# A change to a kernel

A Trainium2 kernel in raw Bass. Each change is traced through the code before it is run; then its result is given, and at the end why.

## The inputs

The reference program's inputs, by name, type and shape:

~~~text
x: float32 [4, 256, 128]
ctx_768: float32 [4, 512, 96]
g_xattn: float32 [1]
g_ffn: float32 [1]
L0_xattn_Wq: float32 [128, 128]
L0_xattn_bq: float32 [128]
L0_xattn_Wk: float32 [96, 128]
L0_xattn_bk: float32 [128]
L0_xattn_Wv: float32 [96, 128]
L0_xattn_bv: float32 [128]
L0_ffn_norm1_w: float32 [128]
L0_ffn_norm2_w: float32 [128]
L0_ffn_wq: float32 [128, 128]
L0_ffn_wk: float32 [128, 128]
L0_ffn_wv: float32 [128, 128]
L0_ffn_wo: float32 [128, 128]
L0_ffn_router_w: float32 [128, 8]
L0_ffn_sh_gate: float32 [128, 256]
L0_ffn_sh_up: float32 [128, 256]
L0_ffn_sh_down: float32 [256, 128]
L0_ffn_e_gate: float32 [8, 128, 256]
L0_ffn_e_up: float32 [8, 128, 256]
L0_ffn_e_down: float32 [8, 256, 128]
~~~

## The kernel

This version passes the check below.

~~~python
from contextlib import ExitStack
import concourse.bass as bass
from concourse import mybir
ALU = mybir.AluOpType
ACT = mybir.ActivationFunctionType
AX_X = mybir.AxisListType.X
F32 = mybir.dt.float32
F32R = mybir.dt.float32r
P = 128
LN_EPS = 1e-5
RMS_EPS = 1e-6
NSTACK = 3
LAG = 13
PV_LAG = LAG + 2
C_LAG = PV_LAG + 16
A_FROM = 9
A_PER_X = 4
M_FROM = 56
M_EVERY = 1
T_FROM = 80
T_EVERY = 2
NEARLY = 3
WARM = 12
NSPLIT = 3
NRAW = 3
def bank_uses(pairs):
    place = {}
    for banks, uses in pairs:
        for n, use in enumerate(uses):
            place[use] = (banks[n % len(banks)], n // len(banks))
    return place
def flamingo_block(nc, x_tiles, ctx_T, attn_w, ffn_w, expert_w, out, NB, L):
    D = x_tiles.shape[2]
    DC, _, LK = ctx_T.shape
    NEXP, _, EW = expert_w.shape
    NE = NEXP - 1
    FF = EW // 3
    NT = NB * L // P
    TB = L // P
    KC = LK // P
    DH = 8
    NH = D // DH
    NG = NH // 2
    NQ = NH // 4
    SCALE_X = float(D) ** -0.5
    SCALE_H = float(DH) ** -0.5
    NHEADS = NB * NH
    HALF = NB * L // 2
    scratch = nc.dram_tensor("split_scratch", [NB, 2, 2, 2, DH, NG, L], F32, kind="Internal").ap()
    SLOTS_X = NT + 5
    misc_at = {}
    for b in range(NB):
        misc_at.setdefault(16 * b + 9, []).append(("mT0", b))
        misc_at.setdefault(16 * b + 17, []).append(("mT1", b))
        steps = [(0, "uT"), (2, "cT"), (4, "wo"), (5, "square"), (7, "h2"), (8, "h2T"), (10, "router")]
        if b % 2:
            steps += [(11, "route_exp1"), (12, "route_top"), (14, "route_exp2"), (15, "route_weights")]
        for off, step in steps:
            misc_at.setdefault(16 * b + C_LAG + off, []).append((step, b))
    SLOTS_A = max(misc_at) + 1
    items = ([(e, 0) for e in range(NEARLY)] + [(e, h) for e in range(NEARLY, NEXP) for h in range(2)]
             + [(e, 1) for e in range(NEARLY)])
    NI = len(items)
    load_of = [0]
    for n in range(1, NI):
        load_of.append(load_of[-1] + (items[n][0] != items[n - 1][0]))
    NLOAD = load_of[-1] + 1
    expert_of = {load: e for load, (e, h) in zip(load_of, items)}
    last_item_of = {load: n for n, load in enumerate(load_of)}
    thirds = [(n, k) for n in range(NI) for k in range(3)] + [(NI, 2)]
    order = [("x", i) for i in range(A_FROM)]
    a = 0
    for i in range(A_FROM, SLOTS_X):
        order += [("x", i)] + [("a", a + j) for j in range(A_PER_X)]
        a += A_PER_X
    early = 0
    for i in range(a, SLOTS_A):
        order.append(("a", i))
        due = M_FROM <= i < T_FROM and (i - M_FROM) % M_EVERY == 0 or i >= T_FROM and (i - T_FROM) % T_EVERY == 0
        if due and early < 3 * NEARLY:
            order.append(("m", early))
            early += 1
    NTANH = -(-early // 3)
    order += [("m", i) for i in range(early, len(thirds))]
    def use_before(n, b):
        return order.index(("m", 3 * (n + 1) + 2)) < order.index(("a", 16 * b + C_LAG + 4))
    pair_uses = {"turn": [("xnT", 0)], "proj": [("k", 0), ("v", 0), ("q", 0)], "sum": [], "misc": []}
    for stage, i in order:
        if stage == "x":
            if i < NT:
                pair_uses["sum"].append(("s", i))
            if 0 <= i - 2 < NT:
                pair_uses["misc"].append(("o", i - 2))
            b = i // 2 + 1
            if i < NT and b < NB:
                if i % 2 == 0:
                    pair_uses["proj"] += [("k", b), ("v", b)]
                else:
                    pair_uses["turn"].append(("xnT", b))
                    pair_uses["proj"].append(("q", b))
            if 0 <= i - 1 < NT:
                pair_uses["turn"].append(("pT", i - 1))
            if i >= 5 and i % 2 == 1 and (i - 5) // 2 < NB:
                pair_uses["turn"].append(("hT", (i - 5) // 2))
            if i >= 6 and i % 2 == 0 and (i - 6) // 2 < NB:
                pair_uses["proj"] += [("qk2", (i - 6) // 2), ("v2", (i - 6) // 2)]
        if stage == "a":
            if i < NHEADS:
                pair_uses["turn"].append(("max", i))
            if 0 <= i - LAG < NHEADS:
                pair_uses["proj"].append(("exp", i - LAG))
            if 0 <= i - PV_LAG < NHEADS and (i - PV_LAG) % 4 == 0:
                pair_uses["sum"].append(("pv", (i - PV_LAG) // 4))
            for step, b in misc_at.get(i, []):
                if step == "uT":
                    pair_uses["misc"] += [("uT", b, 0), ("uT", b, 1)]
                elif step in ("mT0", "mT1"):
                    pair_uses["misc"].append(("mT", b, int(step[2])))
                elif step in ("cT", "wo", "h2T", "router"):
                    pair_uses["misc"].append((step, b))
        if stage == "m":
            n, k = thirds[i]
            if k < 2:
                pair_uses["turn"].append(("gate", n, k))
                pair_uses["proj"].append(("up", n, k))
            elif n >= 1:
                pair_uses["sum"].append(("down", n - 1))
    place = bank_uses([((0, 1), pair_uses["turn"]), ((2, 3), pair_uses["proj"]),
                       ((4, 5), pair_uses["sum"]), ((6, 7), pair_uses["misc"])])
    with ExitStack() as ctx:
        def sb(name, shape, dt=F32):
            return ctx.enter_context(nc.sbuf_tensor(name, shape, dt))
        def sem(name):
            return ctx.enter_context(nc.semaphore(name))
        banks = [ctx.enter_context(nc.psum_tensor(f"bank{i}", [P, 512], F32)) for i in range(8)]
        filled = [sem(f"filled{i}") for i in range(8)]
        emptied = [sem(f"emptied{i}") for i in range(8)]
        ident = sb("ident", [P, P])
        tg = sb("tg", [P, 2])
        warm = sb("warm", [P, 512], F32R)
        attn_s = sb("attn_s", [P, 4 * D + 4])
        Wk_s, Wv_s, Wq_s, bv_row = (attn_s[:, i * D:(i + 1) * D] for i in range(4))
        bk_s, bq_s = attn_s[:, 4 * D:4 * D + 1], attn_s[:, 4 * D + 1:4 * D + 2]
        gates = attn_s[:, 4 * D + 2:4 * D + 4]
        ffn_s = sb("ffn_s", [P, 4 * D + NE + 2])
        wqk = ffn_s[:, 0:2 * D].rearrange("k (i m) -> k i m", i=2)
        wv_s, wo_s = ffn_s[:, 2 * D:3 * D], ffn_s[:, 3 * D:4 * D]
        router_s = ffn_s[:, 4 * D:4 * D + NE]
        n1_s, n2_s = ffn_s[:, 4 * D + NE:4 * D + NE + 1], ffn_s[:, 4 * D + NE + 1:4 * D + NE + 2]
        router_pad = sb("router_pad", [D, P])
        xs = sb("xs", [P, NT, D])
        x1 = sb("x1", [P, NT, D])
        y = sb("y", [P, NT, D])
        ctxT = sb("ctxT", [DC, NB, LK])
        kT = sb("kT", [D, NB, LK])
        vx = sb("vx", [P, NB * KC, D])
        qT = sb("qT", [D, NB, L])
        xnT = sb("xnT", [D, NB, L])
        probs = sb("probs", [P, 2, LK])
        probsT = sb("probsT", [P, 2, KC, P])
        bn6 = sb("bn6", [P, 2, NT, 6])
        mv = sb("mv", [P, 2, NT, 2])
        small = sb("small", [P, 12, NT])
        neg_half = sb("neg_half", [P, 2, TB])
        ms2 = sb("ms2", [P, NT])
        split = sb("split", [P, 2, 2, 2, L], F32R)
        vh = sb("vh", [P, NT, NH, 32])
        q_st = sb("q_st", [P, NSTACK, NG, L], F32R)
        k_st = sb("k_st", [P, NSTACK, NH, L], F32R)
        mxs = sb("mxs", [P, NB, TB, NH])
        negmT = sb("negmT", [NH // 2, 2, L], F32R)
        ep = sb("ep", [P, 3, TB, L])
        u = probsT[:].rearrange("p n c t -> p (n c t)").rearrange("p (g s) -> p g s", g=NQ)
        rden = sb("rden", [P, TB, NH])
        cn = sb("cn", [P, TB, NH, DH])
        cT = sb("cT", [D, L])
        h2 = sb("h2", [P, TB, D])
        h2T = probs[:].rearrange("p n s -> p (n s)").rearrange("p (b s) -> p b s", b=NB)
        h2hi, h2lo = sb("h2hi", [D, NB * L], F32R), sb("h2lo", [D, NB * L], F32R)
        rt = sb("rt", [P, 12, NT, NE])
        rs = sb("rs", [P, 12, NT])
        widx = sb("widx", [P, NE])
        cw = sb("cw", [P, NT, NE])
        raw = sb("raw", [P, NRAW, 3, FF])
        whi, wlo = sb("whi", [D, NSPLIT, 2, FF], F32R), sb("wlo", [D, NSPLIT, 2, FF], F32R)
        silu = kT[:].rearrange("p b t -> p (b t)").rearrange("p (n f t) -> p n f t", n=2, f=2)
        act_t = vx[:].rearrange("p a d -> p (a d)").rearrange("p (n f t) -> p n f t", n=2, f=2)
        ld_x = [sem(f"ld_x{i}") for i in range(2)]
        ld_ctx = [sem(f"ld_ctx{i}") for i in range(2)]
        ld_attn, ld_ffn = sem("ld_attn"), sem("ld_ffn")
        ld_raw = [sem(f"ld_raw{e}") for e in range(NRAW)]
        pads_copied = sem("pads_copied")
        scratch_written = [sem(f"scratch_written{b}") for b in range(NB)]
        stacked = [sem(f"stacked{b}") for b in range(NB)]
        m_placed = [sem(f"m_placed{i}") for i in range(2 * NB)]
        out_stored = sem("out_stored")
        pool_step, dve_step = sem("pool_step"), sem("dve_step")
        ident_ready, tg_ready, xb_ready = sem("ident_ready"), sem("tg_ready"), sem("xb_ready")
        router_ready, vh_ready, zeros_ready, pick_ready = sem("router_ready"), sem("vh_ready"), sem("zeros_ready"), sem("pick_ready")
        m_rows_zero = sem("m_rows_zero")
        xn_ready, hs_ready, hi_ready = sem("xn_ready"), sem("hs_ready"), sem("hi_ready")
        nb_ready = sem("nb_ready")
        norm1_in, norm1_out, norm2_in, norm2_out, norm3_out = (
            sem("norm1_in"), sem("norm1_out"), sem("norm2_in"), sem("norm2_out"), sem("norm3_out"))
        ms2_ready, h2_ready, h2s_ready, w_split = sem("ms2_ready"), sem("h2_ready"), sem("h2s_ready"), sem("w_split")
        tanh_ready, warm_ready = sem("tanh_ready"), sem("warm_ready")
        pv_heads, route_in, route_exp = sem("pv_heads"), sem("route_in"), sem("route_exp")
        def b_of(use):
            return banks[place[use][0]]
        def may_fill(eng, use):
            bank, before = place[use]
            if before:
                eng.wait_ge(emptied[bank], before)
        def full(use):
            return filled[place[use][0]]
        def is_full(eng, use):
            bank, before = place[use]
            eng.wait_ge(filled[bank], before + 1)
        def free(use):
            return emptied[place[use][0]]
        def is_read(eng, use):
            bank, before = place[use]
            eng.wait_ge(emptied[bank], before + 1)
        def pv_done(eng, n):
            if n % 4 == 3:
                is_full(eng, ("pv", n // 4))
            else:
                eng.wait_ge(pv_heads, 3 * (n // 4) + n % 4 + 1)
        block = ctx.enter_context(nc.Block())
        def load_raw(sp, w):
            sp.dma_start(raw[:, w % NRAW].rearrange("p k f -> p (k f)"),
                         expert_w[expert_of[w]]).then_inc(ld_raw[w % NRAW], 16)
        def stack(sp, b):
            s = b % NSTACK
            is_read(sp, ("qk2", b))
            for qk in range(2):
                for part in range(2):
                    sp.dma_start(scratch[b, qk, :, part].rearrange("p d g s -> p (d g) s"),
                                 split[:, b % 2, part, qk, :].bitcast(F32)).then_inc(scratch_written[b], 16)
            sp.wait_ge(scratch_written[b], 64)
            if b == 0:
                sp.wait_ge(zeros_ready, 1)
                sp.wait_ge(pick_ready, 1)
            elif b >= NSTACK:
                sp.wait_ge(m_rows_zero, b - NSTACK + 1)
            for p in range(2):
                for a in range(2):
                    r = 32 * p + 16 * a
                    q_src = scratch[b, 0, p, a].rearrange("d g s -> d (g s)").unsqueeze(0).broadcast_to([2, DH, NG * L])
                    sp.dma_start(q_st[r:r + 16, s].rearrange("r g s -> r (g s)").bitcast(F32),
                                 q_src).then_inc(stacked[b], 16)
                    k_src = scratch[b, 1, p].rearrange("c d g s -> (c d) g s")
                    sp.dma_start(k_st[r:r + 16, s, p::2, :].bitcast(F32), k_src).then_inc(stacked[b], 16)
        def place_m(sp, b, half):
            is_read(sp, ("mT", b, half))
            is_read(sp, ("max", NH * b + 8 * half + 7))
            i, r = 2 * b + half, 64 + 8 * half
            src = negmT[:, i % 2, :].bitcast(F32).unsqueeze(1).broadcast_to([NH // 2, NG // 2, L])
            sp.dma_start(q_st[r:r + 8, b % NSTACK, 4 * half:4 * half + 4, :].bitcast(F32), src).then_inc(m_placed[i], 16)
        @block.sync
        def _(sp):
            sp.dma_start(ctxT[:, 0:1], ctx_T[:, 0:1]).then_inc(ld_ctx[0], 16)
            sp.dma_start(attn_s[:], attn_w).then_inc(ld_attn, 16)
            sp.dma_start(xs[:, 0:4], x_tiles[:, 0:4]).then_inc(ld_x[0], 16)
            sp.dma_start(xs[:, 4:8], x_tiles[:, 4:8]).then_inc(ld_x[1], 16)
            sp.dma_start(ctxT[:, 1:4], ctx_T[:, 1:4]).then_inc(ld_ctx[1], 16)
            sp.dma_start(ffn_s[:], ffn_w).then_inc(ld_ffn, 16)
            for e in range(NRAW):
                load_raw(sp, e)
            sp.wait_ge(zeros_ready, 1)
            sp.wait_ge(pick_ready, 1)
            k_words, q_words = k_st[:].bitcast(F32), q_st[:].bitcast(F32)
            for s in range(1, NSTACK):
                sp.dma_start(k_words[0:32, s, 1::2], k_words[0:32, 0, 1::2]).then_inc(pads_copied, 16)
                sp.dma_start(k_words[32:64, s, 0::2], k_words[32:64, 0, 0::2]).then_inc(pads_copied, 16)
                sp.dma_start(k_words[64:P, s], k_words[64:P, 0]).then_inc(pads_copied, 16)
                sp.dma_start(q_words[64:P, s], q_words[64:P, 0]).then_inc(pads_copied, 16)
            sp.wait_ge(pads_copied, 64 * (NSTACK - 1))
            stack(sp, 0)
            stack(sp, 1)
            place_m(sp, 0, 0)
            stack(sp, 2)
            place_m(sp, 0, 1)
            place_m(sp, 1, 0)
            stack(sp, 3)
            for i in range(3, 8):
                place_m(sp, i // 2, i % 2)
            for w in range(NRAW, NLOAD):
                is_full(sp, ("down", last_item_of[w - NRAW]))
                load_raw(sp, w)
            for h in range(2):
                is_read(sp, ("down", max(n for n, it in enumerate(items) if it[1] == h)))
                sp.dma_start(out[:, h * 4:h * 4 + 4], x1[:, h * 4:h * 4 + 4]).then_inc(out_stored, 16)
            sp.wait_ge(out_stored, 32)
        @block.gpsimd
        def _(pool):
            done = [0]
            def step(ins):
                done[0] += 1
                ins.then_inc(pool_step, 1)
                pool.wait_ge(pool_step, done[0])
            step(nc.gpsimd.memset(ident[:], 0.0))
            nc.gpsimd.affine_select(out=ident[:], in_=ident[:], compare_op=ALU.not_equal, fill=1.0, base=0,
                                    pattern=[[-1, P]], channel_multiplier=1).then_inc(ident_ready, 1)
            step(nc.gpsimd.memset(neg_half[:], -0.5))
            nc.gpsimd.memset(router_pad[:], 0.0).then_inc(pool_step, 1)
            for i in range(NE):
                last = nc.gpsimd.memset(widx[:, i:i + 1], float(NE - i))
            last.then_inc(pool_step, 1)
            done[0] += 2
            pool.wait_ge(ident_ready, 1)
            k_words = k_st[:, 0].bitcast(F32)
            pool.wait_ge(pool_step, done[0])
            step(nc.gpsimd.memset(k_words[0:32, 1::2], 0.0))
            step(nc.gpsimd.memset(k_words[32:64, 0::2], 0.0))
            nc.gpsimd.memset(q_st[64:P, 0].bitcast(F32), 0.0).then_inc(zeros_ready, 1)
            pool.wait_ge(zeros_ready, 1)
            def norm1(b):
                ts = slice(b * TB, (b + 1) * TB)
                pool.wait_ge(norm1_in, b + 1)
                nc.gpsimd.tensor_tensor(small[:, 8, ts], small[:, 0, ts], neg_half[:, 0], ALU.pow).then_inc(norm1_out, 1)
            def norm2(b):
                ts = slice(b * TB, (b + 1) * TB)
                pool.wait_ge(norm2_in, b + 1)
                nc.gpsimd.tensor_tensor(small[:, 5:7, ts], small[:, 3:5, ts], neg_half[:], ALU.pow).then_inc(norm2_out, 1)
            def norm3(b):
                ts = slice(b * TB, (b + 1) * TB)
                pool.wait_ge(ms2_ready, TB * (b + 1))
                step(nc.gpsimd.tensor_scalar(small[:, 7, ts], ms2[:, ts], RMS_EPS, None, ALU.add))
                nc.gpsimd.tensor_tensor(small[:, 11, ts], small[:, 7, ts], neg_half[:, 0], ALU.pow).then_inc(norm3_out, 1)
            for b in range(NB):
                norm1(b)
            pool.wait_ge(ld_attn, 16)
            pool.wait_ge(tg_ready, 1)
            step(nc.gpsimd.tensor_scalar(bv_row, bv_row, tg[:, 0:1], None, ALU.mult))
            for b in range(NB):
                pool.wait_ge(ld_x[b // 2], 16)
                pool.wait_ge(xn_ready, b + 1)
                xb = xs[:, b * TB:(b + 1) * TB, :]
                nc.gpsimd.tensor_tensor(xb, xb, bv_row.unsqueeze(1).broadcast_to([P, TB, D]),
                                        ALU.add).then_inc(xb_ready, 1)
            pool.wait_ge(ld_ffn, 16)
            pool.wait_ge(pool_step, done[0])
            nc.gpsimd.tensor_copy(router_pad[:, 0:NE], router_s).then_inc(router_ready, 1)
            step(nc.gpsimd.memset(vh[:, 0:4], 0.0))
            step(nc.gpsimd.memset(vh[:, 4:8], 0.0))
            nc.gpsimd.memset(vh[:, :, :, DH:DH + 1], 1.0).then_inc(vh_ready, 1)
            def split_weights(w):
                pool.wait_ge(ld_raw[w % NRAW], 16 * (w // NRAW + 1))
                if w >= NSPLIT:
                    is_full(pool, ("up", last_item_of[w - NSPLIT], 1))
                step(nc.gpsimd.tensor_copy(whi[:, w % NSPLIT], raw[:, w % NRAW, 0:2]))
                nc.gpsimd.tensor_tensor(wlo[:, w % NSPLIT], raw[:, w % NRAW, 0:2], whi[:, w % NSPLIT].bitcast(F32),
                                        ALU.subtract).then_inc(w_split, 1)
            norm2(0)
            split_weights(0)
            norm2(1)
            split_weights(1)
            norm2(2)
            norm2(3)
            split_weights(2)
            def split_h2(b):
                is_read(pool, ("h2T", b))
                step(nc.gpsimd.tensor_copy(h2hi[:, b * L:(b + 1) * L], h2T[:, b, :]))
                nc.gpsimd.tensor_tensor(h2lo[:, b * L:(b + 1) * L], h2T[:, b, :],
                                        h2hi[:, b * L:(b + 1) * L].bitcast(F32), ALU.subtract).then_inc(h2s_ready, 1)
            for b in range(NB - NSTACK):
                is_read(pool, ("exp", NH * (b + 1) - 1))
                pool.wait_ge(w_split, NSPLIT)
                nc.gpsimd.memset(q_st[64:96, b % NSTACK].bitcast(F32), 0.0).then_inc(m_rows_zero, 1)
                pool.wait_ge(m_rows_zero, b + 1)
            ahead = NSPLIT
            for b in range(NB):
                norm3(b)
                split_h2(b)
                while ahead < NLOAD and (b == NB - 1 or use_before(last_item_of[ahead - NSPLIT], b + 1)):
                    split_weights(ahead)
                    ahead += 1
        @block.scalar
        def _(act):
            act.wait_ge(ld_attn, 16)
            nc.scalar.activation(tg[:], gates, ACT.Tanh).then_inc(tg_ready, 1)
            def kv(b):
                is_full(act, ("k", b))
                nc.scalar.activation(kT[:, b, :], b_of(("k", b))[:], ACT.Identity,
                                     bias=bk_s).then_inc(free(("k", b)), 1)
                is_full(act, ("v", b))
                nc.scalar.copy(vx[:, b * KC:(b + 1) * KC, :].rearrange("p c d -> p (c d)"),
                               b_of(("v", b))[:]).then_inc(free(("v", b)), 1)
            act.wait_ge(ident_ready, 1)
            pick = ident[64:P, 64:64 + NH].unsqueeze(2).broadcast_to([64, NH, L])
            kv(0)
            nc.scalar.copy(k_st[64:P, 0, :, :], pick).then_inc(pick_ready, 1)
            def x_slot(slot):
                i = slot
                if i < NT:
                    act.wait_ge(nb_ready, i + 1)
                    if i >= 2:
                        is_full(act, ("pT", i - 2))
                    nc.scalar.activation(probs[:, i % 2, :], b_of(("s", i))[:], ACT.Exp, bias=small[:, 1, i:i + 1],
                                         scale=SCALE_X, accum_out=small[:, 2, i:i + 1]).then_inc(free(("s", i)), 1)
                    if i % 2 == 0 and i // 2 + 1 < NB:
                        kv(i // 2 + 1)
                i = slot - 1
                if 0 <= i < NT:
                    is_full(act, ("pT", i))
                    if i >= 2:
                        is_full(act, ("o", i - 2))
                    nc.scalar.copy(probsT[:, i % 2].rearrange("p c t -> p (c t)"),
                                   b_of(("pT", i))[:]).then_inc(free(("pT", i)), 1)
                if slot >= 5 and slot % 2 == 1 and (slot - 5) // 2 < NB:
                    b = (slot - 5) // 2
                    is_full(act, ("hT", b))
                    if b == 0:
                        act.wait_ge(ld_ffn, 16)
                    nc.scalar.activation(xnT[:, b, :], b_of(("hT", b))[:, 0:L], ACT.Copy,
                                         scale=n1_s).then_inc(free(("hT", b)), 1)
                if slot >= 6 and slot % 2 == 0 and (slot - 6) // 2 < NB:
                    b = (slot - 6) // 2
                    is_full(act, ("qk2", b))
                    if b >= 2:
                        act.wait_ge(scratch_written[b - 2], 64)
                    nc.scalar.copy(split[:, b % 2, 0].rearrange("p q s -> p (q s)"),
                                   b_of(("qk2", b))[:]).then_inc(hi_ready, 1)
                    is_full(act, ("v2", b))
                    if b == 0:
                        act.wait_ge(vh_ready, 1)
                    nc.scalar.copy(vh[:, b * TB:(b + 1) * TB, :, 0:DH],
                                   b_of(("v2", b))[:, 0:TB * D].rearrange("p (t h d) -> p t h d", t=TB, h=NH)
                                   ).then_inc(free(("v2", b)), 1)
            def misc(step, b):
                if step in ("mT0", "mT1"):
                    half = int(step[2])
                    i, use = 2 * b + half, ("mT", b, half)
                    is_full(act, use)
                    if i >= 2:
                        act.wait_ge(m_placed[i - 2], 16)
                    nc.scalar.mul(negmT[:, i % 2, :], b_of(use)[0:NH // 2, 0:L], -1.0).then_inc(free(use), 1)
                if step == "cT":
                    is_full(act, ("cT", b))
                    nc.scalar.copy(cT[:], b_of(("cT", b))[:, 0:L]).then_inc(free(("cT", b)), 1)
                if step == "square":
                    is_read(act, ("wo", b))
                    if b >= 1:
                        is_full(act, ("h2T", b - 1))
                    for j in range(TB):
                        i = b * TB + j
                        last = nc.scalar.activation(h2[:, j, :], y[:, i, :], ACT.Square, scale=float(D) ** -0.5,
                                                    accum_out=ms2[:, i:i + 1])
                        last.then_inc(ms2_ready, 1)
                if step == "h2T":
                    is_full(act, ("h2T", b))
                    nc.scalar.activation(h2T[:, b, :], b_of(("h2T", b))[:, 0:L], ACT.Copy,
                                         scale=n2_s).then_inc(free(("h2T", b)), 1)
                ts = slice(4 * (b // 2), 4 * (b // 2) + 4)
                if step == "route_exp1":
                    act.wait_ge(route_in, 2 * (b // 2) + 1)
                    nc.scalar.activation(rt[:, 3, ts, :], rt[:, 2, ts, :], ACT.Exp).then_inc(route_exp, 1)
                if step == "route_exp2":
                    act.wait_ge(route_in, 2 * (b // 2) + 2)
                    nc.scalar.activation(rs[:, 7, ts], rs[:, 6, ts], ACT.Exp).then_inc(route_exp, 1)
            def a_slot(slot):
                n = slot - LAG
                if 0 <= n < NHEADS:
                    is_full(act, ("exp", n))
                    if n >= 3:
                        pv_done(act, n - 3)
                    nc.scalar.activation(ep[:, n % 3].rearrange("p t s -> p (t s)"), b_of(("exp", n))[:],
                                         ACT.Exp, scale=SCALE_H).then_inc(free(("exp", n)), 1)
                n = slot - PV_LAG - 1
                if 0 <= n < NHEADS and n % 4 == 3:
                    g = n // 4
                    is_full(act, ("pv", g))
                    if g >= NQ:
                        is_full(act, ("uT", g // NQ - 1, 1))
                    nc.scalar.copy(u[:, g % NQ, :], b_of(("pv", g))[:, 0:L]).then_inc(free(("pv", g)), 1)
                for step, b in misc_at.get(slot, []):
                    misc(step, b)
            def m_third(n, k):
                if k == 2:
                    return
                is_full(act, ("gate", n, k))
                if n >= 2:
                    is_read(act, ("up", n - 2, k))
                if n < NTANH:
                    nc.scalar.activation(silu[:, n % 2, k, :], b_of(("gate", n, k))[:], ACT.Tanh,
                                         scale=0.5).then_inc(tanh_ready, 1)
                else:
                    nc.scalar.activation(silu[:, n % 2, k, :], b_of(("gate", n, k))[:],
                                         ACT.Silu).then_inc(free(("gate", n, k)), 1)
            for stage, i in order:
                if stage == "x":
                    x_slot(i)
                elif stage == "a":
                    a_slot(i)
                else:
                    m_third(*thirds[i])
        @block.vector
        def _(dve):
            done = [0]
            def step(ins):
                done[0] += 1
                ins.then_inc(dve_step, 1)
                dve.wait_ge(dve_step, done[0])
            def norm_stats(k, b, src):
                for i in range(b * TB, (b + 1) * TB):
                    last = nc.vector.bn_stats(bn6[:, k, i, :], src[:, i, :])
                    last.then_inc(dve_step, 1)
                done[0] += TB
                dve.wait_ge(dve_step, done[0])
                for i in range(b * TB, (b + 1) * TB):
                    last = nc.vector.bn_aggr(mv[:, k, i, :], bn6[:, k, i, :])
                    last.then_inc(dve_step, 1)
                done[0] += TB
                dve.wait_ge(dve_step, done[0])
            def first_stats(b):
                dve.wait_ge(ld_x[b // 2], 16)
                norm_stats(0, b, xs)
                ts = slice(b * TB, (b + 1) * TB)
                nc.vector.tensor_scalar(small[:, 0, ts], mv[:, 0, ts, 1], LN_EPS, None, ALU.add).then_inc(norm1_in, 1)
            def first_norm(b):
                dve.wait_ge(norm1_out, b + 1)
                for i in range(b * TB, (b + 1) * TB):
                    last = nc.vector.tensor_scalar(y[:, i, :], xs[:, i, :], mv[:, 0, i, 0:1], small[:, 8, i:i + 1],
                                                   ALU.subtract, ALU.mult)
                last.then_inc(xn_ready, 1)
            def xn_turn(b):
                is_full(dve, ("xnT", b))
                nc.vector.tensor_copy(xnT[:, b, :], b_of(("xnT", b))[:, 0:L]).then_inc(free(("xnT", b)), 1)
            def q_bias(b):
                if b == 0:
                    dve.wait_ge(ld_attn, 16)
                is_full(dve, ("q", b))
                nc.vector.tensor_scalar(qT[:, b, :], b_of(("q", b))[:, 0:L], bq_s, None,
                                        ALU.add).then_inc(free(("q", b)), 1)
            nc.vector.memset(warm[:].bitcast(F32), 0.0).then_inc(warm_ready, 1)
            first_stats(0)
            first_stats(1)
            first_norm(0)
            xn_turn(0)
            first_norm(1)
            q_bias(0)
            def second_stats(b):
                ts = slice(b * TB, (b + 1) * TB)
                norm_stats(1, b, x1)
                step(nc.vector.tensor_scalar(small[:, 3, ts], mv[:, 1, ts, 1], LN_EPS, None, ALU.add))
                step(nc.vector.reciprocal(small[:, 0, ts], small[:, 3, ts]))
                step(nc.vector.tensor_tensor(small[:, 4, ts], mv[:, 1, ts, 1], small[:, 0, ts], ALU.mult))
                nc.vector.tensor_scalar(small[:, 4, ts], small[:, 4, ts], RMS_EPS, None, ALU.add).then_inc(norm2_in, 1)
            def second_norm(b):
                dve.wait_ge(norm2_out, b + 1)
                for i in range(b * TB, (b + 1) * TB):
                    last = nc.vector.tensor_scalar(y[:, i, :], x1[:, i, :], mv[:, 1, i, 0:1], small[:, 5, i:i + 1],
                                                   ALU.subtract, ALU.mult)
                    last.then_inc(dve_step, 1)
                done[0] += TB
                dve.wait_ge(dve_step, done[0])
                for i in range(b * TB, (b + 1) * TB):
                    last = nc.vector.tensor_scalar(xs[:, i, :], y[:, i, :], small[:, 6, i:i + 1], None, ALU.mult)
                last.then_inc(hs_ready, 1)
            def x_slot(slot):
                i = slot
                if i < NT:
                    is_full(dve, ("s", i))
                    step(nc.vector.reduce_max(small[:, 7, i:i + 1], b_of(("s", i))[:], AX_X))
                    nc.vector.tensor_scalar(small[:, 1, i:i + 1], small[:, 7, i:i + 1], -SCALE_X, None,
                                            ALU.mult).then_inc(nb_ready, 1)
                    b = i // 2 + 1
                    if i % 2 == 0 and b + 1 < NB:
                        first_stats(b + 1)
                    if i % 2 == 1 and b < NB:
                        xn_turn(b)
                        if b + 1 < NB:
                            first_norm(b + 1)
                        q_bias(b)
                i = slot - 2
                if 0 <= i < NT:
                    is_read(dve, ("s", i))
                    if i == 0:
                        dve.wait_ge(tg_ready, 1)
                    step(nc.vector.reciprocal(small[:, 9, i:i + 1], small[:, 2, i:i + 1]))
                    step(nc.vector.tensor_scalar(small[:, 10, i:i + 1], small[:, 9, i:i + 1], tg[:, 0:1], None, ALU.mult))
                    dve.wait_ge(xb_ready, i // TB + 1)
                    is_full(dve, ("o", i))
                    nc.vector.scalar_tensor_tensor(out=x1[:, i, :], in0=b_of(("o", i))[:, 0:D],
                                                   scalar=small[:, 10, i:i + 1], in1=xs[:, i, :],
                                                   op0=ALU.mult, op1=ALU.add).then_inc(free(("o", i)), 1)
                    if i % TB == TB - 1:
                        for t in range(TB):
                            is_read(dve, ("o", i - t))
                        second_stats(i // TB)
                if slot >= 4 and slot % 2 == 0 and (slot - 4) // 2 < NB:
                    second_norm((slot - 4) // 2)
                if slot >= 6 and slot % 2 == 0 and (slot - 6) // 2 < NB:
                    b = (slot - 6) // 2
                    dve.wait_ge(hi_ready, b + 1)
                    nc.vector.tensor_tensor(split[:, b % 2, 1].rearrange("p q s -> p (q s)"), b_of(("qk2", b))[:],
                                            split[:, b % 2, 0].rearrange("p q s -> p (q s)").bitcast(F32),
                                            ALU.subtract).then_inc(free(("qk2", b)), 1)
            def routing(kind, h):
                ts = slice(4 * h, 4 * h + 4)
                wide = [P, 4, NE]
                def spread(col):
                    return rs[:, col, ts].unsqueeze(2).broadcast_to(wide)
                lg, d1, ex, pr, eq, key, oh1, p2, oh2 = (rt[:, c, ts, :] for c in (1, 2, 3, 4, 5, 6, 7, 8, 9))
                order = widx[:].unsqueeze(1).broadcast_to(wide)
                if kind == "router":
                    is_read(dve, ("router", 2 * h + 1))
                    step(nc.vector.tensor_reduce(rs[:, 0, ts], lg, AX_X, ALU.max))
                    nc.vector.tensor_tensor(d1, lg, spread(0), ALU.subtract).then_inc(route_in, 1)
                if kind == "route_top":
                    dve.wait_ge(route_exp, 2 * h + 1)
                    step(nc.vector.tensor_reduce(rs[:, 1, ts], ex, AX_X, ALU.add))
                    step(nc.vector.reciprocal(rs[:, 2, ts], rs[:, 1, ts]))
                    step(nc.vector.tensor_tensor(pr, ex, spread(2), ALU.mult))
                    step(nc.vector.tensor_reduce(rs[:, 3, ts], pr, AX_X, ALU.max))
                    step(nc.vector.tensor_tensor(eq, pr, spread(3), ALU.is_equal))
                    step(nc.vector.tensor_tensor(key, eq, order, ALU.mult))
                    step(nc.vector.tensor_reduce(rs[:, 4, ts], key, AX_X, ALU.max))
                    step(nc.vector.tensor_tensor(oh1, order, spread(4), ALU.is_equal))
                    step(nc.vector.scalar_tensor_tensor(out=p2, in0=oh1, scalar=-2.0, in1=pr, op0=ALU.mult, op1=ALU.add))
                    step(nc.vector.tensor_reduce(rs[:, 5, ts], p2, AX_X, ALU.max))
                    nc.vector.tensor_tensor(rs[:, 6, ts], rs[:, 5, ts], rs[:, 3, ts], ALU.subtract).then_inc(route_in, 1)
                    step(nc.vector.tensor_tensor(eq, p2, spread(5), ALU.is_equal))
                    step(nc.vector.tensor_tensor(key, eq, order, ALU.mult))
                    step(nc.vector.tensor_reduce(rs[:, 8, ts], key, AX_X, ALU.max))
                    step(nc.vector.tensor_tensor(oh2, order, spread(8), ALU.is_equal))
                if kind == "route_weights":
                    dve.wait_ge(route_exp, 2 * h + 2)
                    step(nc.vector.tensor_scalar(rs[:, 9, ts], rs[:, 7, ts], 1.0, None, ALU.add))
                    step(nc.vector.reciprocal(rs[:, 10, ts], rs[:, 9, ts]))
                    step(nc.vector.tensor_scalar(rs[:, 10, ts], rs[:, 10, ts], tg[:, 1:2], None, ALU.mult))
                    step(nc.vector.tensor_tensor(rs[:, 11, ts], rs[:, 10, ts], rs[:, 7, ts], ALU.mult))
                    step(nc.vector.tensor_tensor(oh1, oh1, spread(10), ALU.mult))
                    step(nc.vector.tensor_tensor(oh2, oh2, spread(11), ALU.mult))
                    step(nc.vector.tensor_tensor(cw[:, ts, :], oh1, oh2, ALU.add))
            def misc(kind, b):
                ts = slice(b * TB, (b + 1) * TB)
                if kind == "uT":
                    for j in range(TB):
                        is_full(dve, ("uT", b, j))
                        heads = b_of(("uT", b, j))[:].rearrange("p (h c) -> p h c", c=32)
                        step(nc.vector.reciprocal(rden[:, j, :], heads[:, :, DH]))
                        if b >= 1 and j == 0:
                            is_full(dve, ("cT", b - 1))
                        last = nc.vector.tensor_tensor(cn[:, j], heads[:, :, 0:DH],
                                                       rden[:, j, :].unsqueeze(2).broadcast_to([P, NH, DH]), ALU.mult)
                        last.then_inc(free(("uT", b, j)), 1)
                if kind == "wo":
                    is_full(dve, ("wo", b))
                    yb = y[:, ts, :].rearrange("p t d -> p (t d)")
                    nc.vector.tensor_tensor(yb, b_of(("wo", b))[:, 0:TB * D], yb, ALU.add).then_inc(free(("wo", b)), 1)
                    is_read(dve, ("wo", b))
                    xb = x1[:, ts, :].rearrange("p t d -> p (t d)")
                    step(nc.vector.scalar_tensor_tensor(out=xb, in0=yb, scalar=tg[:, 1:2], in1=xb,
                                                        op0=ALU.mult, op1=ALU.add))
                if kind == "h2":
                    dve.wait_ge(norm3_out, b + 1)
                    for j in range(TB):
                        i = b * TB + j
                        last = nc.vector.tensor_scalar(h2[:, j, :], y[:, i, :], small[:, 11, i:i + 1], None, ALU.mult)
                    last.then_inc(h2_ready, 1)
                if kind == "router":
                    is_full(dve, ("router", b))
                    logits = b_of(("router", b))[:, 0:TB * P].rearrange("p (t e) -> p t e", t=TB)[:, :, 0:NE]
                    nc.vector.tensor_copy(rt[:, 1, ts, :], logits).then_inc(free(("router", b)), 1)
                    if b % 2:
                        routing(kind, b // 2)
                if kind in ("route_top", "route_weights"):
                    routing(kind, b // 2)
            def a_slot(slot):
                n = slot
                if n < NHEADS:
                    is_full(dve, ("max", n))
                    nc.vector.tensor_reduce(mxs[:, n // NH, :, n % NH],
                                            b_of(("max", n))[:].rearrange("p (t s) -> p t s", t=TB),
                                            AX_X, ALU.max).then_inc(free(("max", n)), 1)
                for kind, b in misc_at.get(slot, []):
                    misc(kind, b)
            def accumulate(n):
                e, h = items[n]
                is_full(dve, ("down", n))
                for j in range(4):
                    i = 4 * h + j
                    c = tg[:, 1:2] if e == 0 else cw[:, i, e - 1:e]
                    last = nc.vector.scalar_tensor_tensor(out=x1[:, i, :], in0=b_of(("down", n))[:, j * D:(j + 1) * D],
                                                          scalar=c, in1=x1[:, i, :], op0=ALU.mult, op1=ALU.add)
                last.then_inc(free(("down", n)), 1)
            def m_third(n, k):
                if k < 2:
                    gated, up, out_t = silu[:, n % 2, k, :], ("up", n, k), act_t[:, n % 2, k, :]
                    if n < NTANH:
                        dve.wait_ge(tanh_ready, 2 * n + k + 1)
                        nc.vector.scalar_tensor_tensor(out=gated, in0=gated, scalar=1.0, in1=b_of(("gate", n, k))[:],
                                                       op0=ALU.add, op1=ALU.mult).then_inc(free(("gate", n, k)), 1)
                    is_read(dve, ("gate", n, k))
                    is_full(dve, up)
                    if n >= 2:
                        is_full(dve, ("down", n - 2))
                    if n < NTANH:
                        nc.vector.scalar_tensor_tensor(out=out_t, in0=gated, scalar=0.5, in1=b_of(up)[:],
                                                       op0=ALU.mult, op1=ALU.mult).then_inc(free(up), 1)
                    else:
                        nc.vector.tensor_tensor(out_t, gated, b_of(up)[:], ALU.mult).then_inc(free(up), 1)
                elif n >= 1:
                    if n >= 2:
                        is_read(dve, ("down", n - 2))
                    accumulate(n - 1)
            for stage, i in order:
                if stage == "x":
                    x_slot(i)
                elif stage == "a":
                    a_slot(i)
                else:
                    m_third(*thirds[i])
        @block.tensor
        def _(pe):
            def written(use):
                is_read(pe, use)
            def kv(b):
                pe.wait_ge(ld_ctx[min(b, 1)], 16)
                may_fill(pe, ("k", b))
                pe.matmul(b_of(("k", b))[:], Wk_s[0:DC], ctxT[:, b, :], start=True, stop=True).then_inc(full(("k", b)), 1)
                may_fill(pe, ("v", b))
                for c in range(KC):
                    last = pe.matmul(b_of(("v", b))[:, c * D:(c + 1) * D], ctxT[:, b, c * P:(c + 1) * P], Wv_s[0:DC],
                                     start=True, stop=True)
                last.then_inc(full(("v", b)), 1)
            def xn_turn(b):
                pe.wait_ge(xn_ready, b + 1)
                may_fill(pe, ("xnT", b))
                for j in range(TB):
                    last = pe.transpose(b_of(("xnT", b))[:, j * P:(j + 1) * P], y[:, b * TB + j, :], ident[:])
                last.then_inc(full(("xnT", b)), 1)
            def q_proj(b):
                written(("xnT", b))
                may_fill(pe, ("q", b))
                pe.matmul(b_of(("q", b))[:, 0:L], Wq_s, xnT[:, b, :], start=True, stop=True
                          ).then_inc(full(("q", b)), 1)
            pe.wait_ge(ident_ready, 1)
            pe.wait_ge(warm_ready, 1)
            for i in range(WARM):
                pe.matmul(b_of(("k", 0))[:], warm[:, 0:P], warm[:], start=True, stop=True)
            pe.wait_ge(ld_attn, 16)
            kv(0)
            xn_turn(0)
            q_proj(0)
            def x_slot(slot):
                i = slot
                if i < NT:
                    b = i // TB
                    if i % TB == 0:
                        written(("k", b))
                        written(("q", b))
                    may_fill(pe, ("s", i))
                    pe.matmul(b_of(("s", i))[:], qT[:, b, (i % TB) * P:(i % TB + 1) * P], kT[:, b, :],
                              start=True, stop=True).then_inc(full(("s", i)), 1)
                i = slot - 2
                if 0 <= i < NT:
                    written(("pT", i))
                    written(("v", i // TB))
                    may_fill(pe, ("o", i))
                    for c in range(KC):
                        last = pe.matmul(b_of(("o", i))[:, 0:D], probsT[:, i % 2, c, :], vx[:, (i // TB) * KC + c, :],
                                         start=(c == 0), stop=(c == KC - 1))
                    last.then_inc(full(("o", i)), 1)
                b = slot // 2 + 1
                if slot < NT and b < NB:
                    if slot % 2 == 0:
                        kv(b)
                    else:
                        xn_turn(b)
                        q_proj(b)
                i = slot - 1
                if 0 <= i < NT:
                    written(("s", i))
                    may_fill(pe, ("pT", i))
                    for c in range(KC):
                        last = pe.transpose(b_of(("pT", i))[:, c * P:(c + 1) * P], probs[:, i % 2, c * P:(c + 1) * P],
                                            ident[:])
                    last.then_inc(full(("pT", i)), 1)
                if slot >= 5 and slot % 2 == 1 and (slot - 5) // 2 < NB:
                    b = (slot - 5) // 2
                    pe.wait_ge(hs_ready, b + 1)
                    may_fill(pe, ("hT", b))
                    for j in range(TB):
                        last = pe.transpose(b_of(("hT", b))[:, j * P:(j + 1) * P], xs[:, b * TB + j, :], ident[:])
                    last.then_inc(full(("hT", b)), 1)
                if slot >= 6 and slot % 2 == 0 and (slot - 6) // 2 < NB:
                    b = (slot - 6) // 2
                    written(("hT", b))
                    if b == 0:
                        pe.wait_ge(ld_ffn, 16)
                    may_fill(pe, ("qk2", b))
                    for i in range(2):
                        last = pe.matmul(b_of(("qk2", b))[:, i * L:(i + 1) * L], wqk[:, i, :], xnT[:, b, :],
                                         start=True, stop=True)
                    last.then_inc(full(("qk2", b)), 1)
                    may_fill(pe, ("v2", b))
                    for j in range(TB):
                        last = pe.matmul(b_of(("v2", b))[:, j * D:(j + 1) * D], xnT[:, b, j * P:(j + 1) * P], wv_s,
                                         start=True, stop=True)
                    last.then_inc(full(("v2", b)), 1)
            def misc(step, b):
                if step in ("mT0", "mT1"):
                    half = int(step[2])
                    use = ("mT", b, half)
                    is_read(pe, ("max", NH * b + 8 * half + 7))
                    may_fill(pe, use)
                    for j in range(TB):
                        last = pe.transpose(b_of(use)[0:NH // 2, j * P:(j + 1) * P],
                                            mxs[:, b, j, 8 * half:8 * half + 8], ident[:])
                    last.then_inc(full(use), 1)
                if step == "uT":
                    is_read(pe, ("pv", NQ * (b + 1) - 1))
                    for j in range(TB):
                        may_fill(pe, ("uT", b, j))
                        for g in range(NQ):
                            last = pe.transpose(b_of(("uT", b, j))[:, g * P:(g + 1) * P], u[:, g, j * P:(j + 1) * P],
                                                ident[:])
                        last.then_inc(full(("uT", b, j)), 1)
                if step == "cT":
                    for j in range(TB):
                        written(("uT", b, j))
                    may_fill(pe, ("cT", b))
                    for j in range(TB):
                        last = pe.transpose(b_of(("cT", b))[:, j * P:(j + 1) * P], cn[:, j].rearrange("p h d -> p (h d)"),
                                            ident[:])
                    last.then_inc(full(("cT", b)), 1)
                if step == "wo":
                    written(("cT", b))
                    may_fill(pe, ("wo", b))
                    for j in range(TB):
                        last = pe.matmul(b_of(("wo", b))[:, j * D:(j + 1) * D], cT[:, j * P:(j + 1) * P], wo_s,
                                         start=True, stop=True)
                    last.then_inc(full(("wo", b)), 1)
                if step == "h2T":
                    pe.wait_ge(h2_ready, b + 1)
                    may_fill(pe, ("h2T", b))
                    for j in range(TB):
                        last = pe.transpose(b_of(("h2T", b))[:, j * P:(j + 1) * P], h2[:, j, :], ident[:])
                    last.then_inc(full(("h2T", b)), 1)
                if step == "router":
                    is_read(pe, ("h2T", b))
                    if b == 0:
                        pe.wait_ge(router_ready, 1)
                    may_fill(pe, ("router", b))
                    for j in range(TB):
                        last = pe.matmul(b_of(("router", b))[:, j * P:(j + 1) * P], h2T[:, b, j * P:(j + 1) * P],
                                         router_pad[:], start=True, stop=True)
                    last.then_inc(full(("router", b)), 1)
            def a_slot(slot):
                n = slot
                if n < NHEADS:
                    b, h = n // NH, n % NH
                    if h == 0:
                        pe.wait_ge(stacked[b], 128)
                    may_fill(pe, ("max", n))
                    for j in range(TB):
                        last = pe.matmul(b_of(("max", n))[:, j * L:(j + 1) * L],
                                         q_st[:, b % NSTACK, h // 2, j * P:(j + 1) * P],
                                         k_st[:, b % NSTACK, h, :], start=True, stop=True)
                    last.then_inc(full(("max", n)), 1)
                n = slot - LAG
                if 0 <= n < NHEADS:
                    b, h = n // NH, n % NH
                    if h % 8 == 0:
                        pe.wait_ge(m_placed[2 * b + h // 8], 16)
                    may_fill(pe, ("exp", n))
                    for j in range(TB):
                        last = pe.matmul(b_of(("exp", n))[:, j * L:(j + 1) * L],
                                         k_st[:, b % NSTACK, h, j * P:(j + 1) * P],
                                         q_st[:, b % NSTACK, h // 2, :], start=True, stop=True)
                    last.then_inc(full(("exp", n)), 1)
                n = slot - PV_LAG
                if 0 <= n < NHEADS:
                    b, h = n // NH, n % NH
                    is_read(pe, ("exp", n))
                    if h == 0:
                        written(("v2", b))
                    if n % 4 == 0:
                        may_fill(pe, ("pv", n // 4))
                    r = 32 * (n % 4)
                    for j in range(TB):
                        last = pe.matmul(b_of(("pv", n // 4))[r:r + 32, 0:L], vh[:, b * TB + j, h, :], ep[:, n % 3, j, :],
                                         start=(j == 0), stop=(j == TB - 1), tile_position=(0, r))
                    last.then_inc(pv_heads if n % 4 < 3 else full(("pv", n // 4)), 1)
                for step, b in misc_at.get(slot, []):
                    misc(step, b)
            def down_proj(n):
                is_read(pe, ("up", n, 1))
                may_fill(pe, ("down", n))
                for j in range(4):
                    for f in range(2):
                        last = pe.matmul(b_of(("down", n))[:, j * D:(j + 1) * D], act_t[:, n % 2, f, j * P:(j + 1) * P],
                                         raw[:, load_of[n] % NRAW, 2, f * D:(f + 1) * D], start=(f == 0), stop=(f == 1))
                last.then_inc(full(("down", n)), 1)
            def m_third(n, k):
                if k == 2:
                    if n >= 1:
                        down_proj(n - 1)
                    return
                h = items[n][1]
                w = load_of[n]
                pe.wait_ge(w_split, w + 1)
                pe.wait_ge(h2s_ready, 2 * h + 2)
                hs, fs = slice(h * HALF, (h + 1) * HALF), slice(k * P, (k + 1) * P)
                for i, use in ((0, ("gate", n, k)), (1, ("up", n, k))):
                    may_fill(pe, use)
                    bank = b_of(use)
                    pe.matmul(bank[:], whi[:, w % NSPLIT, i, fs], h2hi[:, hs], start=True, stop=False)
                    pe.matmul(bank[:], whi[:, w % NSPLIT, i, fs], h2lo[:, hs], start=False, stop=False)
                    last = pe.matmul(bank[:], wlo[:, w % NSPLIT, i, fs], h2hi[:, hs], start=False, stop=True)
                    last.then_inc(full(use), 1)
            for stage, i in order:
                if stage == "x":
                    x_slot(i)
                elif stage == "a":
                    a_slot(i)
                else:
                    m_third(*thirds[i])
def kernel(**inputs):
    import numpy as np
    import concourse.bacc as _bacc
    from concourse import mybir as _mybir
    from concourse.bass_utils import run_bass_kernel_spmd as _run
    get = {k.removeprefix("L0_"): np.asarray(v) for k, v in inputs.items()}
    x, context = get["x"], get["ctx_768"]
    NB, L, D = x.shape
    NE = get["ffn_router_w"].shape[1]
    DC, f32 = context.shape[2], x.dtype
    def rows(a):
        return np.broadcast_to(a.reshape(1, -1), (D, a.size))
    def whole(a):
        return np.concatenate([a, np.zeros((D - a.shape[0], a.shape[1]), f32)])
    def by_parity(w):
        return w.reshape(D, 8, 2, 8).transpose(0, 2, 3, 1).reshape(D, D)
    col = lambda a: a.reshape(D, 1)
    attn_w = np.concatenate([whole(get["xattn_Wk"]), whole(get["xattn_Wv"]), get["xattn_Wq"], rows(get["xattn_bv"]),
                             col(get["xattn_bk"]), col(get["xattn_bq"]), rows(get["g_xattn"]), rows(get["g_ffn"])], 1)
    ffn_w = np.concatenate([by_parity(get["ffn_wq"]), by_parity(get["ffn_wk"]), get["ffn_wv"], get["ffn_wo"],
                            get["ffn_router_w"], col(get["ffn_norm1_w"]), col(get["ffn_norm2_w"])], 1)
    def expert(gate, up, down):
        return np.concatenate([gate, up, down.reshape(2, D, D).transpose(1, 0, 2).reshape(D, 2 * D)], 1)
    expert_w = np.stack([expert(get["ffn_sh_gate"], get["ffn_sh_up"], get["ffn_sh_down"])]
                        + [expert(get["ffn_e_gate"][e], get["ffn_e_up"][e], get["ffn_e_down"][e]) for e in range(NE)])
    arrays = {
        "x_tiles": x.reshape(NB * L // D, D, D).transpose(1, 0, 2),
        "ctx_T": context.transpose(2, 0, 1),
        "attn_w": attn_w,
        "ffn_w": ffn_w,
        "expert_w": expert_w,
    }
    arrays = {k: np.ascontiguousarray(a) for k, a in arrays.items()}
    nc = _bacc.Bacc("TRN2", target_bir_lowering=False, num_devices=1)
    args = [nc.dram_tensor(k, a.shape, _mybir.dt.from_np(a.dtype), kind="ExternalInput").ap() for k, a in arrays.items()]
    out = nc.dram_tensor("out_0_dram", arrays["x_tiles"].shape, _mybir.dt.from_np(f32), kind="ExternalOutput").ap()
    flamingo_block(nc, *args, out, NB, L)
    r = _run(nc, [arrays], core_ids=[0])
    return r.results[0]["out_0_dram"].transpose(1, 0, 2).reshape(NB, L, D)
~~~

## The check

Each version is built for the chip and then run in the instruction-level simulator with its race detector on. The run must end, and the outputs must be finite and agree with the reference within bounds. A version can fail by a data race, a semaphore race, a deadlock, NaN or inf, wrong values, a read of memory that it has not written, or a refusal by the build. The simulator fills memory that was never written with NaN and refuses most reads of bytes that still belong to an earlier tile.

## Change 1, to the kernel above

~~~diff
--- before.py
+++ after.py
@@ -19,7 +19,7 @@
 M_EVERY = 1
 T_FROM = 80
 T_EVERY = 2
-NEARLY = 3
+NEARLY = 5
 WARM = 12
 NSPLIT = 3
 NRAW = 3
~~~

### Trace

1. The diff has one hunk: `NEARLY = 3` becomes 5. It alters `items`, `load_of`, `NLOAD`, `thirds`, the early `m` entries in `order`, and `NTANH`. Through `order` it alters every `place` entry, that is, the banks and counts of `filled` and `emptied`. It also moves the `raw` and `whi`/`wlo` ring waits on SP and Pool. No tile shape changes.

2. Sizes. `for i in range(3, 8): place_m` and the x halves fit NB=4, L=256, NT=8, NH=16, NHEADS=64. SLOTS_X = 13, so x slots 9..12 carry a slots 0..15. From there a slots run to 94 (48+31+15). Early thirds are due at every slot from 56 to 79, with the cap `early < 3 * NEARLY` now 15. Thirds 0..14 therefore follow slots 56..70; before the change only 0..8 did, at slots 56..64. NTANH is 5.

3. Are the weights for items 3 and 4 available in time? Thirds 9 and 12, after slots 65 and 68, wait `w_split` 4 and 5. On Pool, after split_h2(1), `use_before(0, 2)` compares m5 (slot 61) with a67: true, so split 3 is issued. `use_before(1, 2)` compares m8 (slot 64): true, so split 4. `use_before(2, 2)` compares m11, which follows a67: false. Both needed splits precede norm3(2).

4. Could SP be late with load 3? It follows place_m for i=7, which needs max 63 (slot 63) and `mT` (3,1) (slot 65). On PE, a65 comes before m9, and on ACT the negation is in a65 too. Load 3 then waits `is_full(sp, ("down", 0))`, issued at m5, slot 61. Load 4 waits down 1 at m8. No cycle there.

5. Are h2 and the routing weights ready? Items 0..4 have h=0 and wait `h2s_ready` 2; block 1's h2T is at slot 55. `accumulate(1)` reads `cw` at m8, slot 64, after `route_weights` at slot 62 on the same DVE queue, whose last `step` waits for completion. This closes.

6. Banks 4 and 5 ("sum") alternate between `pv` groups and `down` uses. A pv group starts when (slot-15)%4 == 0 and is filled over four slots: pv11 at 59..62, pv12 at 63..66, pv13 at 67..70, pv14 from 71. Downs come at thirds 5, 8, 11, 14: d0 at 61, d1 at 64, d2 at 67, d3 at 70. In each slot the a stage precedes the m stage, so the sum order is pv11, d0, pv12, d1, pv13, d2, d3, pv14. In the earlier version only d0 and d1 were early, each with a pv on both sides.

7. Which bank does d3 get? `place[use] = (banks[n % len(banks)], n // len(banks))` gives consecutive uses alternate banks. pv13, d2, d3 are consecutive, so d3 lands in pv13's bank, one use later. Its `may_fill` therefore requires the emptied count that includes pv13.

8. Who empties pv13, and when? The last head is 55, issued by PE at a70, so the group is full before m14. The only release is ACT's `nc.scalar.copy(u[:, g % NQ, :], ...).then_inc(free(("pv", g)), 1)`, under `n = slot - PV_LAG - 1` with n%4 == 3. With n=55 that is slot 71.

9. Can ACT reach that copy while PE stands at m14? ACT's `a_slot(71)` begins with `n = slot - LAG` = 58, which is below 64, so it runs `is_full(act, ("exp", 58))` first. PE issues exp 58 in its own a_slot(71). PE's stream is a70, m14, a71, and m14 is thirds[14] = (4, 2), which calls `down_proj(3)`. Its `may_fill(pe, ("down", 3))` waits for pv13's release. PE waits for ACT's copy at slot 71; ACT waits for PE's exp matmuls at slot 71. Each wait stands ahead of the needed increment in its own engine's program.

10. Could another increment release the bank? `emptied` of that bank grows only by its own uses, each of which is placed in turn; the next after pv13 is d3 itself. No extra increment exists, so the cycle does not depend on timing.

11. Remaining places: `silu` and `act_t` keep their depth-two guards (`up` n-2 read, `down` n-2 full), and `tanh_ready` counts 2n+k+1 up to 10 match NTANH 5. Splits 5 and 6 come after split_h2(2), at or after slot 71, and are not needed by thirds up to 14.

12. Forecast: the one fault found is a circular wait between PE (down 3, third 14) and ACT (exp 58 ahead of the pv13 copy), certain on every schedule. The printed lines show no race before it. The run should stop in a deadlock.

Verdict before the run: it deadlocks (chance of passing: 3 in 100).

### Result

The version deadlocked.

~~~text
DeadlockException: Deadlock detected!
simulate(): machine quiescent with 48 timeline(s) still parked — deadlock:
  core 0 I-1402: parked on SemWait { wait: SyncWait { sync_type: semaphore, id: 105, ant_name: Some("filled5"), wait_mode: sem_ge_imm, wait_value: Some(13), wait_reg: None }, receive_overhead_ns: 7 }
  core 0 I-162: parked on SemWait { wait: SyncWait { sync_type: semaphore, id: 105, ant_name: Some("filled5"), wait_mode: sem_ge_imm, wait_value: Some(13), wait_reg: None }, receive_overhead_ns: 0 }
  core 0 I-2711: parked on SemWait { wait: SyncWait { sync_type: semaphore, id: 113, ant_name: Some("emptied5"), wait_mode: sem_ge_imm, wait_value: Some(12), wait_reg: None }, receive_overhead_ns: 29 }
[cut]
~~~

## Trying a fix

Steps 7 to 9 found it. `pv13` is bank 5's twelfth use and `("down", 3)` its thirteenth, so I-2711's `emptied5` 12 is PE's `may_fill`. The `filled5` 13 waits, I-1402 and I-162, are for `down` 3, likely on SP and DVE; the list is cut.

~~~diff
--- before.py
+++ after.py
@@ -461,4 +461,11 @@
                     nc.scalar.activation(rs[:, 7, ts], rs[:, 6, ts], ACT.Exp).then_inc(route_exp, 1)
             def a_slot(slot):
+                n = slot - PV_LAG - 1
+                if 0 <= n < NHEADS and n % 4 == 3:
+                    g = n // 4
+                    is_full(act, ("pv", g))
+                    if g >= NQ:
+                        is_full(act, ("uT", g // NQ - 1, 1))
+                    nc.scalar.copy(u[:, g % NQ, :], b_of(("pv", g))[:, 0:L]).then_inc(free(("pv", g)), 1)
                 n = slot - LAG
                 if 0 <= n < NHEADS:
@@ -468,11 +475,4 @@
                     nc.scalar.activation(ep[:, n % 3].rearrange("p t s -> p (t s)"), b_of(("exp", n))[:],
                                          ACT.Exp, scale=SCALE_H).then_inc(free(("exp", n)), 1)
-                n = slot - PV_LAG - 1
-                if 0 <= n < NHEADS and n % 4 == 3:
-                    g = n // 4
-                    is_full(act, ("pv", g))
-                    if g >= NQ:
-                        is_full(act, ("uT", g // NQ - 1, 1))
-                    nc.scalar.copy(u[:, g % NQ, :], b_of(("pv", g))[:, 0:L]).then_inc(free(("pv", g)), 1)
                 for step, b in misc_at.get(slot, []):
                     misc(step, b)
~~~

At slot 71 ACT now copies `pv13`, filled by PE in slot 70, before it waits for exp 58, so `down` 3 gets its bank. Each moved copy needs only the preceding PE slot and an earlier `uT`, so the move itself adds no circular wait. `place`, the counts and the tile sizes stay. The remaining risk is a fault in the unseen tail with five early items, where the expert loads grow by two; recounting the rings shows none. Chance of passing: 90 in 100.

The patched version passed the check.

The pass confirms that the patched version ends with values within bounds and no race reported; it was not run on a chip. The patch cures the fault and keeps all five early items. It gives up one order: in every fourth slot ACT now starts exp n only after the copy of the pv group. Placing third 14 behind slot 71 in `order` would also break the cycle.

## Why change 1 failed

The rule comes from the code: an engine may not wait for a release that another engine has placed behind a wait on the first engine's own later work. Before the change only d0 and d1 (d is `down`) were early. d0 followed pv10 in its bank, which ACT copies in slot 59, and d1 followed d0, which DVE releases. A chip would hang as well, since the Trainium skill's page on hangs names unsatisfiable semaphore waits as a cause.

The trace in hindsight. Step 9 decided it, resting on the bank assignment of step 7 and the release slot of step 8, and recounting confirms all three. Step 1 overstates: NI stays 2 * NEXP whatever `NEARLY` is, so `thirds` does not change, and the `place` entries of uses ahead of third 9 keep their banks and counts, so not every entry changes. Neither slip touches the verdict. The message settles which bank and count were meant, values the trace left unstated. ACT's wait on exp 58 is not among the printed lines; that half of the cycle is read from the code, and the patch, which only moves the copy ahead of that wait, bears it out. The patched version, which keeps the early thirds in their places, showed no other fault in the check.

To carry over. When a change alters the order of uses in a bank rotation, list the new use order with banks. Then check that neither the release of each use's previous occupant, nor any wait ahead of that release on the releasing engine, needs something that the waiting engine issues after its own wait. The release may share a slot with such a wait, as in the patch, if it comes first.
